# A change to a kernel

A Trainium2 kernel in Tile for eight cores. Each change is traced through the code before it is run; then its result is given, and at the end why.

## The inputs

From the reference program:

~~~python
kernel_name = 'mk_pixart_seq_d2_seqx_r4_8d52cf'
~~~

The reference program's inputs, by name, type and shape, before any split over the cores:

~~~text
x: bfloat16 [2, 1024, 256]
ctx_1024: bfloat16 [2, 154, 256]
cond_1024: bfloat16 [2, 256]
L0_xcond_Wq: bfloat16 [256, 256]
L0_xcond_bq: bfloat16 [256]
L0_xcond_Wkv: bfloat16 [256, 512]
L0_xcond_bkv: bfloat16 [512]
L0_xcond_Wp: bfloat16 [256, 256]
L0_xcond_bp: bfloat16 [256]
L0_xcond_Wss_q: bfloat16 [256, 512]
L0_xcond_bss_q: bfloat16 [512]
L0_xcond_Wss_kv: bfloat16 [256, 512]
L0_xcond_bss_kv: bfloat16 [512]
L1_xcond_ln_gamma: bfloat16 [256]
L1_xcond_ln_beta: bfloat16 [256]
L1_xcond_Wq: bfloat16 [256, 256]
L1_xcond_Wk: bfloat16 [256, 256]
L1_xcond_Wv: bfloat16 [256, 256]
L1_xcond_router_W: bfloat16 [768, 3]
L1_xcond_router_b: bfloat16 [3]
L1_xcond_e_w1: bfloat16 [3, 768, 512]
L1_xcond_e_b1: bfloat16 [3, 512]
L1_xcond_e_w2: bfloat16 [3, 512, 256]
L1_xcond_e_b2: bfloat16 [3, 256]
L1_xcond_gate_w1: bfloat16 [768, 256]
L1_xcond_gate_b1: bfloat16 [256]
L1_xcond_gate_w2: bfloat16 [256, 256]
L1_xcond_gate_b2: bfloat16 [256]
L1_xcond_out_w: bfloat16 [256, 256]
L1_xcond_out_b: bfloat16 [256]
~~~

## The kernel

This version passes the check below.

~~~python
import random
from contextlib import ExitStack
from concourse import bass, mybir
from concourse.libnrt import get_dma_mask_from_physical, ArmIdentity
from concourse.replica_groups import logical_to_physical_core_id
BF = mybir.dt.bfloat16
F32 = mybir.dt.float32
ACT = mybir.ActivationFunctionType
ALU = mybir.AluOpType
AX = mybir.AxisListType
EPS = 1e-5
PLAN = (0, 0.0, 0.3)
FLAG = lambda v: v > 0
NK, NR, HK = 154, 26, 77
def input_shard_spec():
    return {
        "x": ("core_a", ("core_b", "hbm"), None),
        "ctx_1024": ("core_a", None, None),
        "cond_1024": ("core_a", None),
    }
def kernel(tc, ins, outs):
    nc = tc.nc
    out = outs[0]
    x_d = ins["x"][0]
    ctx_d = ins["ctx_1024"][0]
    cond_d = ins["cond_1024"]
    I0 = {k[len("L0_xcond_"):]: v for k, v in ins.items() if k.startswith("L0_xcond_")}
    I1 = {k[len("L1_xcond_"):]: v for k, v in ins.items() if k.startswith("L1_xcond_")}
    with ExitStack() as es:
        cp = es.enter_context(tc.sbuf_pool(name="const", bufs=1))
        wk = es.enter_context(tc.sbuf_pool(name="work", bufs=2))
        pp = es.enter_context(tc.psum_pool(name="ps", bufs=3))
        def ct(shape, dt, name):
            return cp.tile(shape, dt, name=name)
        def pmm(shape, dt=F32):
            return pp.tile(shape, dt, name="mm", tag="mm", bufs=5)
        def psc():
            return pp.tile([128, 4, 128], F32, name="sc", tag="sc", bufs=3)
        V, A, P, T = nc.vector, nc.scalar, nc.gpsimd, nc.tensor
        def rows(v, n):
            return v.rearrange("(r c) -> r c", c=128)
        xt = ct([128, 2, 256], BF, "xt")
        ctx = ct([HK, 2, 256], BF, "ctx")
        rowsA = ct([10, 128], BF, "rowsA")
        rowsB = ct([20, 128], BF, "rowsB")
        brow = ct([128, 768], BF, "brow")
        eb2 = ct([128, 768], BF, "eb2")
        gb2 = ct([128, 256], BF, "gb2")
        ob = ct([128, 256], BF, "ob")
        rW = ct([128, 6, 3], BF, "rW")
        WA = ct([128, 4096], BF, "WA")
        P.dma_start(out=rowsA[0:2, :], in_=rows(cond_d[0], 2))
        P.dma_start(out=rowsA[6:10, :], in_=rows(I0["bss_kv"], 4))
        nc.sync.dma_start(out=ctx[:], in_=ctx_d.rearrange("(p j) c -> p j c", j=2))
        nc.sync.dma_start(out=xt[:], in_=x_d.rearrange("(t p) c -> p t c", p=128))
        def wload(src, name, kt, n, at=None):
            t = ct([128, kt, n], BF, name) if at is None else WA[:, at:at + kt * n].rearrange("p (k n) -> p k n", k=kt)
            nc.sync.dma_start(out=t if at is not None else t[:], in_=src.rearrange("(k p) n -> p k n", p=128))
            return t
        def rload(t, r, v, n):
            nc.sync.dma_start(out=t[r:r + n, :], in_=rows(v, n))
        def brload(c, v, eng=None):
            (eng or nc.sync).dma_start(out=brow[0:1, c:c + v.shape[0]], in_=v.rearrange("(o n) -> o n", o=1))
        ident = ct([128, 128], BF, "ident")
        V.memset(ident[:], 1.0)
        zt = ct([128, 256], BF, "zt")
        V.memset(zt[:], 0.0)
        ones = ct([128, 128], BF, "ones")
        V.memset(ones[:], 1.0)
        mask8 = ct([128, 8], F32, "mask8")
        V.memset(mask8[:], 1.0)
        blk = ct([128, 4], F32, "blk")
        V.memset(blk[:], 1.0)
        st9 = ct([128, 6, 9], F32, "st9")
        V.memset(st9[:], 0.0)
        addc = ct([128, 10], F32, "addc")
        V.memset(addc[:], 0.0)
        V.memset(st9[:, :, 8:9], 256 * EPS)
        V.memset(addc[:, 2:4], 1.0)
        V.memset(addc[:, 6:8], 1.0)
        vext = ct([128, 16, 17], BF, "vext")
        V.memset(vext[:, :, 16:17], 1.0)
        V.memset(brow[:], 0.0)
        hbT = ct([128, 128], BF, "hbT")
        V.memset(hbT[:], 0.0)
        ebase = ct([128, 3], F32, "ebase")
        V.memset(ebase[:], 2.718281828459045)
        rload(rowsA, 2, I0["bss_q"], 4)
        Wsskv = wload(I0["Wss_kv"], "Wsskv", 2, 512, 0)
        Wkv = wload(I0["Wkv"], "Wkv", 2, 512, 2048)
        Wssq = wload(I0["Wss_q"], "Wssq", 2, 512, 1024)
        rload(rowsB, 0, I0["bq"], 2)
        Wq0 = wload(I0["Wq"], "Wq0", 2, 256, 3072)
        Wk1 = wload(I1["Wk"], "Wk1", 2, 256, 3584)
        brload(512, I0["bkv"][256:512])
        Wq1 = wload(I1["Wq"], "Wq1", 2, 256)
        Wv1 = wload(I1["Wv"], "Wv1", 2, 256)
        Wp = wload(I0["Wp"], "Wp", 2, 256)
        Gw1 = wload(I1["gate_w1"], "Gw1", 6, 256)
        brload(0, I0["bp"])
        rload(rowsB, 2, I1["ln_gamma"], 2)
        W1 = [wload(I1["e_w1"][0], "W1_0", 6, 512)]
        rload(rowsB, 4, I1["ln_beta"], 2)
        rload(rowsB, 6, I1["gate_b1"], 2)
        nc.sync.dma_start(out=rowsB[8:20, :], in_=I1["e_b1"].rearrange("e (r c) -> (e r) c", c=128))
        W1.append(wload(I1["e_w1"][1], "W1_1", 6, 512))
        nc.sync.dma_start(out=rW[:], in_=I1["router_W"].rearrange("(k p) n -> p k n", p=128))
        W1.append(wload(I1["e_w1"][2], "W1_2", 6, 512))
        Gw2 = wload(I1["gate_w2"], "Gw2", 2, 256)
        bc = lambda v, n: v.rearrange("(o n) -> o n", o=1).to_broadcast([128, n])
        nc.sync.dma_start(out=gb2[:], in_=bc(I1["gate_b2"], 256))
        W2 = ct([128, 12, 256], BF, "W2")
        nc.sync.dma_start(out=W2[:], in_=I1["e_w2"].rearrange("e (k p) n -> p (e k) n", p=128))
        nc.sync.dma_start(out=eb2[:], in_=bc(I1["e_b2"].rearrange("e h -> (e h)"), 768))
        Wo = wload(I1["out_w"], "Wo", 2, 256)
        nc.sync.dma_start(out=ob[:], in_=bc(I1["out_b"], 256))
        P.affine_select(out=ident[:], in_=ident[:], pattern=[[-1, 128]], compare_op=ALU.is_equal, fill=0.0, base=0, channel_multiplier=1)
        P.affine_select(out=mask8[:], in_=mask8[:], pattern=[[-16, 8]], compare_op=ALU.is_ge, fill=0.0, base=0, channel_multiplier=1)
        mhalf = ct([128, 2], F32, "mhalf")
        P.memset(mhalf[:], -0.5)
        P.affine_select(out=mask8[:], in_=mask8[:], pattern=[[16, 8]], compare_op=ALU.is_ge, fill=0.0, base=15, channel_multiplier=-1)
        P.affine_select(out=blk[:], in_=blk[:], pattern=[[-32, 4]], compare_op=ALU.is_ge, fill=0.0, base=0, channel_multiplier=1)
        P.affine_select(out=blk[:], in_=blk[:], pattern=[[32, 4]], compare_op=ALU.is_ge, fill=0.0, base=NR - 1, channel_multiplier=-1)
        xkvR = ct([128, 2, 4, 32], BF, "xkvR")
        P.memset(xkvR[:], 0.0)
        krem = ct([128, 2, 8, 32], BF, "krem")
        vrem = ct([128, 4, 4, 17], BF, "vrem")
        P.memset(krem[:], 0.0)
        fl = [None]
        def fill(n, w=256):
            if fl[0] is None:
                fl[0] = pp.tile([128, 512], F32, name="fl", tag="sc", bufs=3)
            for _ in range(n):
                T.matmul(fl[0][:, 0:w], lhsT=ones[:], rhs=zt[:, 0:w], start=True, stop=True)
        def ln_stat(src, i, mv, n):
            V.bn_stats(out=st9[:n, i, 0:6], in_=src)
            V.bn_aggr(out=mv, in_=st9[:n, i, :])
        def ln_apply(dst, src, mv, rs, i, n):
            V.tensor_scalar(out=dst, in0=src, scalar1=mv[:n, i, 0:1], scalar2=rs[:n, i:i + 1], op0=ALU.subtract, op1=ALU.mult)
        mask128 = ct([128, 8, 128], BF, "mask128")
        kT = ct([128, 2, NK], BF, "kT")
        km = ct([128, 2, 8, 128], BF, "km")
        def mk_mask(j):
            if j < 4:
                A.activation(mask128[:, j, :], ones[:], ACT.Copy, scale=mask8[:, j:j + 1])
            else:
                P.tensor_scalar(out=mask128[:, j, :], in0=ones[:], scalar1=mask8[:, j:j + 1], scalar2=1.0, op0=ALU.mult, op1=ALU.mult)
        def mk_km(hg):
            m, q = hg // 2, hg % 2
            V.tensor_tensor(out=km[:, m, q * 4:q * 4 + 4, :], in0=kT[:, m, 0:128].unsqueeze(1).to_broadcast([128, 4, 128]), in1=mask128[:, q * 4:q * 4 + 4, :], op=ALU.mult)
        colsA = ct([128, 10], F32, "colsA")
        colsB = ct([128, 20], F32, "colsB")
        mvc = ct([128, 2, 2], F32, "mvc")
        rsc = ct([128, 2], F32, "rsc")
        mvx = ct([128, 2, 2], F32, "mvx")
        rsx = ct([128, 2], F32, "rsx")
        th = ct([128, 2], F32, "th")
        su = ct([128, 2], BF, "su")
        hk = ct([HK, 2, 256], BF, "hk")
        hx = ct([128, 2, 256], BF, "hx")
        anch = ct([128, 2], BF, "anch")
        ctxT = ct([128, 2, NK], BF, "ctxT")
        ss = ct([128, 2, 4], F32, "ss")
        xkvT = ct([128, 2, NK], BF, "xkvT")
        xqT = ct([128, 2, 256], BF, "xqT")
        qT = ct([128, 2, 256], BF, "qT")
        def mod_mm(W):
            pss = pmm([128, 4])
            for m in range(4):
                for k in range(2):
                    T.matmul(pss[:, m:m + 1], lhsT=W[:, k, m * 128:(m + 1) * 128], rhs=su[:, k:k + 1], start=(k == 0), stop=(k == 1))
            return pss
        def mod_add(w, pss):
            V.scalar_tensor_tensor(out=ss[:, w, :], in0=pss[:], scalar=0.5, in1=colsA[:, 2 + w * 4:6 + w * 4], op0=ALU.mult, op1=ALU.add)
        def front():
            fill(9)
            for j in range(3):
                mk_mask(j)
            for j in range(2):
                V.bn_stats(out=st9[:HK, j, 0:6], in_=ctx[:, j, :])
            for j in range(2):
                V.bn_aggr(out=mvc[:HK, j, :], in_=st9[:HK, j, :])
            P.tensor_tensor(out=rsc[:HK], in0=mvc[:HK, :, 1], in1=mhalf[:HK], op=ALU.pow)
            pC = pmm([128, 2, 2, 80], BF)
            for m in range(2):
                for j in range(2):
                    T.transpose(pC[:, m, j, 0:HK], ctx[:, j, m * 128:(m + 1) * 128], ident[:HK, :HK])
            fill(1)
            pA = pmm([128, 10], BF)
            T.transpose(pA[:], rowsA[:], ident[0:10, 0:10])
            fill(4)
            V.bn_stats(out=st9[:, 2, 0:6], in_=xt[:, 0, :])
            V.tensor_tensor(out=colsA[:], in0=pA[:], in1=addc[:], op=ALU.add)
            A.activation(th[:], colsA[:, 0:2], ACT.Tanh, scale=0.5)
            V.bn_stats(out=st9[:, 3, 0:6], in_=xt[:, 1, :])
            V.scalar_tensor_tensor(out=su[:], in0=th[:], scalar=1.0, in1=colsA[:, 0:2], op0=ALU.add, op1=ALU.mult)
            for j in range(2):
                V.bn_aggr(out=mvx[:, j, :], in_=st9[:, 2 + j, :])
            P.tensor_tensor(out=rsx[:], in0=mvx[:, :, 1], in1=mhalf[:], op=ALU.pow)
            A.copy(ctxT[:].rearrange("p m (j k) -> p m j k", j=2), pC[:, :, :, 0:HK])
            mk_mask(3)
            pss = mod_mm(Wsskv)
            fill(1)
            for j in range(2):
                ln_apply(hk[:, j, :], ctx[:, j, :], mvc, rsc, j, HK)
            mod_add(1, pss)
            pT = [pmm([128, 2, 80], BF) for _ in range(2)]
            for j in range(2):
                for m in range(2):
                    T.transpose(pT[m][:, j, 0:HK], hk[:, j, m * 128:(m + 1) * 128], ident[:HK, :HK])
                if j == 0:
                    fill(1, 64)
            v2 = lambda m: xkvT[:, m, :].rearrange("p (j k) -> p j k", j=2)
            A.activation(v2(1), pT[1][:, :, 0:HK], ACT.Identity, scale=ss[:, 1, 1:2], bias=ss[:, 1, 3:4])
            ln_apply(hx[:, 0, :], xt[:, 0, :], mvx, rsx, 0, 128)
            V.tensor_scalar(out=v2(0), in0=pT[0][:, :, 0:HK], scalar1=ss[:, 1, 0:1], scalar2=ss[:, 1, 2:3], op0=ALU.mult, op1=ALU.add)
            for j in range(4, 8):
                mk_mask(j)
            pss = mod_mm(Wssq)
            ln_apply(hx[:, 1, :], xt[:, 1, :], mvx, rsx, 1, 128)
            mod_add(0, pss)
            pK = [pmm([128, NK]) for _ in range(2)]
            for m in range(2):
                for k in range(2):
                    T.matmul(pK[m][:], lhsT=Wkv[:, k, m * 128:(m + 1) * 128], rhs=xkvT[:, k, :], start=(k == 0), stop=(k == 1))
            A.copy(kT[:, 0, :], pK[0][:])
            P.tensor_copy(xkvR[:, :, :, 0:NR], xkvT[:, :, 128:NK].unsqueeze(2).to_broadcast([128, 2, 4, NR]))
            pX = [pp.tile([128, 256], BF, name="pX", tag="sc", bufs=3) for _ in range(2)]
            for m in range(2):
                for t in range(2):
                    T.transpose(pX[m][:, t * 128:(t + 1) * 128], hx[:, t, m * 128:(m + 1) * 128], ident[:])
            A.activation(xqT[:, 1, :], pX[1][:], ACT.Identity, scale=ss[:, 0, 1:2], bias=ss[:, 0, 3:4])
            V.tensor_scalar(out=xqT[:, 0, :], in0=pX[0][:], scalar1=ss[:, 0, 0:1], scalar2=ss[:, 0, 2:3], op0=ALU.mult, op1=ALU.add)
            A.copy(kT[:, 1, :], pK[1][:])
            pB = pmm([128, 20], BF)
            T.transpose(pB[0:128, 0:2], rowsB[0:2, :], ident[0:2, 0:2])
            mk_km(0)
            V.tensor_copy(colsB[:, 0:2], pB[:, 0:2])
            fill(1)
            pQ = [pmm([128, 256]) for _ in range(2)]
            for m in range(2):
                for k in range(2):
                    T.matmul(pQ[m][:], lhsT=Wq0[:, k, m * 128:(m + 1) * 128], rhs=xqT[:, k, :], start=(k == 0), stop=(k == 1))
            V.tensor_scalar(out=qT[:, 0, :], in0=pQ[0][:], scalar1=colsB[:, 0:1], scalar2=None, op0=ALU.add)
            A.activation(qT[:, 1, :], pQ[1][:], ACT.Identity, bias=colsB[:, 1:2])
            pV = pmm([128, 256])
            for k in range(2):
                T.matmul(pV[:], lhsT=xkvT[:, k, 0:128], rhs=Wkv[:, k, 256:512], start=(k == 0), stop=False)
            T.matmul(pV[:], lhsT=ones[:], rhs=brow[:, 512:768], start=False, stop=True)
            A.copy(vext[:, :, 0:16], pV[:].rearrange("p (h d) -> p h d", d=16))
            for m in range(2):
                P.tensor_tensor(out=krem[:, m, :, 0:NR], in0=kT[:, m, 128:NK].unsqueeze(1).to_broadcast([128, 8, NR]), in1=mask8[:].unsqueeze(2).to_broadcast([128, 8, NR]), op=ALU.mult)
            P.tensor_copy(vrem[:, :, :, 16], blk[:].unsqueeze(1).to_broadcast([128, 4, 4]))
            P.tensor_copy(anch[:], colsA[:, 0:2])
            brload(256, I1["router_b"], P)
            fl[0] = None
        ops, sinks = [], []
        NOW = {"T": 16.5, "A": 17.0, "V": 16.45, "P": 18.7}
        class Bank:
            def __init__(self, shape, dt=F32, tag="mm"):
                self.shape, self.dt, self.tag, self.tile, self.left, self.end = shape, dt, tag, None, 0, 0.0
            def __getitem__(self, key):
                if self.tile is None:
                    self.tile = pp.tile(self.shape, self.dt, name="b" + self.tag, tag=self.tag, bufs=SLOTS[self.tag])
                return self.tile[key]
        SLOTS = {"sc": 3, "mm": 5}
        class Op:
            pass
        def op(eng, dur, fn, deps=(), banks=(), rel=0.0):
            o = Op()
            o.eng, o.dur, o.fn, o.deps, o.banks, o.rel, o.end, o.prio = eng, dur / 1000, fn, [d for d in deps if d], list(banks), rel, None, 0.0
            for b in o.banks:
                b.left += 1
            ops.append(o)
            return o
        def lat(a, b):
            if a.eng == b.eng:
                return {"V": 0.128, "P": 0.128, "T": 0.0, "A": 0.1}[a.eng]
            return 0.2 if a.eng == "T" else 0.18 if b.eng == "T" else 0.145
        def plan(seed, noise, look):
            rng = random.Random(seed)
            for o in ops:
                o.pr, o.end, o.p2 = o.prio, None, 0.0
            for o in reversed(ops):
                o.pr += o.dur
                for d in o.deps:
                    d.pr = max(d.pr, o.pr + lat(d, o))
            for o in ops:
                o.pr += noise * rng.gauss(0, 1)
            left, bend = {}, {}
            for o in ops:
                for b in o.banks:
                    left[b] = left.get(b, 0) + 1
            free, todo, order = dict(NOW), list(ops), []
            freed = {"sc": [0.0] * 3, "mm": [0.0] * 5}
            opened = set()
            while todo:
                best = {}
                for o in todo:
                    st = max(free[o.eng], o.rel)
                    for d in o.deps:
                        if d.end is None:
                            st = None
                            break
                        st = max(st, d.end + lat(d, o))
                    if st is None:
                        continue
                    ok = True
                    for b in o.banks:
                        if b not in opened:
                            if not freed[b.tag]:
                                ok = False
                                break
                            st = max(st, min(freed[b.tag]) + 0.2)
                    if ok:
                        best.setdefault(o.eng, []).append((st, o))
                pick = None
                for eng, c in best.items():
                    st, o = min(c, key=lambda x: x[0])
                    for st2, o2 in sorted(c, key=lambda x: -x[1].pr):
                        if o2.pr > o.pr + 0.3 and st2 < st + look * o.dur or st2 <= st + 0.05 and o2.pr > o.pr:
                            st, o = st2, o2
                            break
                    if pick is None or st < pick[0]:
                        pick = (st, o)
                if pick is None:
                    return None
                st, o = pick
                o.end = st + o.dur
                free[o.eng] = o.end
                for b in o.banks:
                    if b not in opened:
                        opened.add(b)
                        freed[b.tag].remove(min(freed[b.tag]))
                    left[b] -= 1
                    bend[b] = max(bend.get(b, 0.0), o.end)
                    if left[b] == 0:
                        freed[b.tag].append(bend[b])
                todo.remove(o)
                order.append((st, len(order), o))
            order.sort(key=lambda x: x[:2])
            return order, [o.end for o in sinks]
        def schedule():
            for _, _, o in plan(*PLAN)[0]:
                o.fn()
        def mmv(out, l, r, start, stop):
            T.matmul(out, lhsT=l, rhs=r, start=start, stop=stop, skip_group_check=True)
        C = 0.52
        PT = ct([128, 2, 16, 128], BF, "PT")
        PR = ct([128, 2, 4, 128], BF, "PR")
        okf = ct([128, 2, 32], BF, "okf")
        bad = ct([1, 1], mybir.dt.int32, "bad")
        cnt = ct([1, 1], F32, "cnt")
        K1T = ct([128, 2, NK], BF, "K1T")
        WqT = ct([128, 2, 2, 128], BF, "WqT")
        G = ct([128, 2, NK], BF, "G")
        V1 = ct([HK, 2, 256], BF, "V1")
        hb = ct([128, 14], BF, "hb")
        hbF = ct([128, 14], F32, "hbF")
        nxT = ct([128, 2, 256], BF, "nxT")
        x1 = ct([128, 2, 256], F32, "x1")
        OT = ct([128, 2, 256], BF, "OT")
        evT = ct([128, 2, 256], BF, "evT")
        pr = ct([128, 2, 3], F32, "pr")
        hT = ct([128, 2, 14, 128], BF, "hT")
        g = ct([128, 2, 256], F32, "g")
        tg = ct([128, 2, 256], F32, "tg")
        mine = [ct([128, 256], BF, f"mine{t}") for t in range(2)]
        toks = [slice(0, 128), slice(128, 256)]
        pO = [Bank([128, 16, 17]) for _ in range(2)]
        kmo = [None] + [op("V", 335, lambda hg=hg: mk_km(hg)) for hg in range(1, 4)]
        bV2 = Bank([128, 256])
        def f_v2():
            for k in range(2):
                mmv(bV2[:], xkvR[:, k, :, :], Wkv[:, k, 256:512], k == 0, False)
            mmv(bV2[:], ones[:], brow[:, 512:768], False, True)
        def f_vrem():
            V.tensor_tensor(out=vrem[:, :, :, 0:16], in0=bV2[:].rearrange("p (g j d) -> p g j d", g=4, j=4), in1=blk[:].unsqueeze(1).unsqueeze(3).to_broadcast([128, 4, 4, 16]), op=ALU.mult)
        v2o = op("T", 400, f_v2, banks=[bV2])
        vrem_o = op("V", 335, f_vrem, [v2o], [bV2])
        safe = [None]
        pvs = [None, None]
        prev_s = prev_e = None
        for i in range(10):
            t, hg = i // 5, i % 5
            b = Bank([128, 4, 128], tag="sc")
            def f_s(b=b, t=t, hg=hg):
                last = safe[0] is None
                for j in range(4):
                    if hg < 4:
                        mmv(b[:, j, :], km[:, hg // 2, (hg % 2) * 4 + j, :], qT[:, hg // 2, toks[t]], True, last)
                        row = ident[:, hg * 4 + j:hg * 4 + j + 1].to_broadcast([128, 128])
                    else:
                        mmv(b[:, j, :], krem[:, j // 2, (j % 2) * 4:(j % 2) * 4 + 4, :], qT[:, j // 2, toks[t]], True, last)
                        row = None if last else safe[1][:, j, :]
                    if not last:
                        mmv(b[:, j, :], row, safe[0][:, t, :], False, True)
            def f_e(b=b, t=t, hg=hg):
                A.activation(PT[:, t, hg * 4:hg * 4 + 4, :] if hg < 4 else PR[:, t], b[:], ACT.Exp, scale=0.25)
            def f_pv(t=t, hg=hg):
                for j in range(4):
                    if hg < 4:
                        h = hg * 4 + j
                        mmv(pO[t][:, h, :], PT[:, t, h, :], vext[:, h, :], h == 0, False)
                    else:
                        mmv(pO[t][:, j * 4:j * 4 + 4, :], PR[:, t, j, :], vrem[:, j], False, j == 3)
            so = op("T", 270, f_s, [prev_s, kmo[hg] if hg < 4 else None], [b])
            eo = op("A", 478, f_e, [so, prev_e], [b])
            pvs[t] = op("T", 75 if hg < 4 else 145, f_pv, [eo, pvs[t], vrem_o if hg == 4 else None], [pO[t]])
            prev_s, prev_e = so, eo
        bK1, bW, bG = Bank([128, 2, NK]), Bank([128, 2, 2, 128], BF), Bank([128, 2, NK])
        bV1 = [Bank([128, 256]) for _ in range(2)]
        bB = Bank([128, 20], BF)
        def f_k1():
            for m in range(2):
                for k in range(2):
                    mmv(bK1[:, m, :], Wk1[:, k, m * 128:(m + 1) * 128], ctxT[:, k, :], k == 0, k == 1)
        def f_w():
            for h in range(2):
                for f in range(2):
                    T.transpose(bW[:, h, f, :], Wq1[:, f, h * 128:(h + 1) * 128], ident[:])
        def f_g():
            for f in range(2):
                for h in range(2):
                    mmv(bG[:, f, :], WqT[:, h, f, :], K1T[:, h, :], h == 0, h == 1)
        def f_v1(j):
            for k in range(2):
                mmv(bV1[j][:HK], ctxT[:, k, j * HK:(j + 1) * HK], Wv1[:, k, :], k == 0, k == 1)
        o = op("T", 320, f_k1, banks=[bK1])
        k1o = op("V", 385, lambda: V.tensor_copy(K1T[:], bK1[:]), [o], [bK1])
        o = op("T", 266, f_w, banks=[bW])
        wqo = op("V", 331, lambda: V.tensor_copy(WqT[:], bW[:]), [o], [bW])
        o = op("T", 320, f_g, [k1o, wqo], [bG])
        go = op("V", 385, lambda: V.tensor_scalar(out=G[:], in0=bG[:], scalar1=1.0 / 16, scalar2=None, op0=ALU.mult), [o], [bG])
        v1o = []
        for j in range(2):
            o = op("T", 266, lambda j=j: f_v1(j), banks=[bV1[j]], rel=17.5)
            v1o.append(op("V", 331, lambda j=j: V.tensor_copy(V1[:, j, :], bV1[j][:HK]), [o], [bV1[j]]))
        o = op("T", 30, lambda: T.transpose(bB[:], rowsB[:], ident[0:20, 0:20]), banks=[bB], rel=20.6)
        cbo = op("V", 85, lambda: V.tensor_copy(colsB[:, 2:20], bB[:, 2:20]), [o], [bB])
        def w1(i, k):
            if i < 2:
                return Gw1[:, k, i * 128:(i + 1) * 128]
            return W1[(i - 2) // 4][:, k, ((i - 2) % 4) * 128:((i - 2) % 4 + 1) * 128]
        WREL = [19.6, 22.6, 24.0, 25.2]
        HREL = [22.6, 24.0, 25.2, 25.2]
        bA = Bank([128, 14])
        bH = Bank([14, 128], BF)
        def f_anch(r):
            for i in r:
                for k in range(2):
                    T.matmul(bA[:, i:i + 1], lhsT=w1(i, 4 + k), rhs=anch[:, k:k + 1], start=(k == 0), stop=(k == 1))
        o = None
        for q, r in enumerate((range(2), range(2, 6), range(6, 10), range(10, 14))):
            o = op("T", 52 * len(r), lambda r=r: f_anch(r), [o], [bA], rel=WREL[q])
        o = hbfo = op("V", 83, lambda: V.tensor_tensor(out=hbF[:], in0=bA[:], in1=colsB[:, 6:20], op=ALU.add), [o, cbo], [bA])
        o = op("P", 130, lambda: P.tensor_copy(hb[:], hbF[:]), [o])
        o = op("T", 70, lambda: T.transpose(bH[:], hb[:], ident[:]), [o], [bH])
        hbo = op("V", 131, lambda: V.tensor_copy(hbT[0:14, :], bH[:]), [o], [bH])
        nxo, evo, x1o, exps = [None] * 2, [None] * 2, [None] * 2, [None] * 2
        oks = []
        def post(t):
            tok = toks[t]
            rD = wk.tile([128, 16], F32, name="rD")
            O = wk.tile([128, 256], BF, name="O")
            mv = wk.tile([128, 1, 2], F32, name="mvn")
            rs = wk.tile([128, 1], F32, name="rsn")
            n1 = wk.tile([128, 256], BF, name="n1")
            nm = wk.tile([128, 1], F32, name="nm")
            P1 = wk.tile([128, NK], BF, name="P1")
            d1 = wk.tile([128, 1], F32, name="d1")
            P1T = wk.tile([HK, 2, 128], BF, name="P1T")
            px, bT = Bank([128, 256]), Bank([128, 2, 128], BF)
            bN = [Bank([128, 128], BF) for _ in range(2)]
            bS, bP = Bank([128, NK]), Bank([128, 2, 128], BF)
            bE = [Bank([128, 128]) for _ in range(2)]
            o = op("V", 165, lambda: V.reciprocal(rD[:], pO[t][:, :, 16]), [pvs[t]], [pO[t]])
            oks.append(op("P", 130, lambda: P.tensor_scalar(out=okf[:, t, 0:16], in0=rD[:], scalar1=1e-30, scalar2=None, op0=ALU.is_ge), [o]))
            oks.append(op("P", 130, lambda: P.tensor_scalar(out=okf[:, t, 16:32], in0=rD[:], scalar1=1e30, scalar2=None, op0=ALU.is_le), [o]))
            oo = op("V", 335, lambda: V.tensor_tensor(out=O[:].rearrange("p (h d) -> p h d", d=16), in0=pO[t][:, :, 0:16], in1=rD[:].unsqueeze(2).to_broadcast([128, 16, 16]), op=ALU.mult), [o], [pO[t]])
            def f_x():
                mmv(px[:], ident[:], xt[:, t, :], True, False)
                mmv(px[:], ones[:], brow[:, 0:256], False, False)
            xo = op("T", 266, f_x, [o], [px], rel=20.0)
            def f_t(src, dst):
                for m in range(2):
                    T.transpose(dst[:, m, :], src[:, m * 128:(m + 1) * 128], ident[:])
            o = op("T", 133, lambda: f_t(O, bT), [oo], [bT])
            o = op("V", 198, lambda: V.tensor_copy(OT[:, :, tok], bT[:]), [o], [bT])
            def f_wp():
                for k in range(2):
                    mmv(px[:], OT[:, k, tok], Wp[:, k, :], False, k == 1)
            o = op("T", 266, f_wp, [o, xo], [px])
            st = op("V", 331, lambda: V.bn_stats(out=st9[:, 4 + t, 0:6], in_=px[:]), [o], [px])
            ag = op("V", 78, lambda: V.bn_aggr(out=mv[:, 0, :], in_=st9[:, 4 + t, :]), [st])
            po = op("P", 505, lambda: P.tensor_tensor(out=rs[:], in0=mv[:, :, 1], in1=mhalf[:, 0:1], op=ALU.pow), [ag])
            x1o[t] = op("A", 264, lambda: A.copy(x1[:, t, :], px[:]), [st], [px])
            o = op("V", 323, lambda: ln_apply(n1[:], x1[:, t, :], mv, rs, 0, 128), [po, x1o[t]])
            n0 = op("T", 66, lambda: T.transpose(bN[0][:], n1[:, 0:128], ident[:]), [o], [bN[0]])
            n1o = op("T", 66, lambda: T.transpose(bN[1][:], n1[:, 128:256], ident[:]), [o], [bN[1]])
            a = op("V", 252, lambda: V.tensor_scalar(out=nxT[:, 0, tok], in0=bN[0][:], scalar1=colsB[:, 2:3], scalar2=colsB[:, 4:5], op0=ALU.mult, op1=ALU.add), [n0, cbo], [bN[0]])
            b = op("A", 344, lambda: A.activation(nxT[:, 1, tok], bN[1][:], ACT.Identity, scale=colsB[:, 3:4], bias=colsB[:, 5:6]), [n1o, cbo], [bN[1]])
            nxo[t] = [a, b]
            def f_s():
                for k in range(2):
                    mmv(bS[:], nxT[:, k, tok], G[:, k, :], k == 0, k == 1)
            o = op("T", 160, f_s, [a, b, go], [bS])
            o = op("V", 225, lambda: V.tensor_reduce(out=nm[:], in_=bS[:], axis=AX.X, op=ALU.max, negate=True), [o], [bS])
            exps[t] = o = op("A", 366, lambda: A.activation(P1[:], bS[:], ACT.Exp, bias=nm[:], accum_out=d1[:]), [o], [bS])
            o = op("V", 75, lambda: V.reciprocal(d1[:], d1[:]), [o])
            o = op("V", 169, lambda: V.tensor_scalar(out=P1[:], in0=P1[:], scalar1=d1[:], scalar2=None, op0=ALU.mult), [o])
            def f_p():
                for j in range(2):
                    T.transpose(bP[:HK, j, :], P1[:, j * HK:(j + 1) * HK], ident[:])
            o = op("T", 133, f_p, [o], [bP])
            po = op("V", 198, lambda: V.tensor_copy(P1T[:], bP[:HK]), [o], [bP])
            def f_ev(m):
                for j in range(2):
                    mmv(bE[m][:], V1[:, j, m * 128:(m + 1) * 128], P1T[:, j, :], j == 0, j == 1)
            e0 = op("T", 133, lambda: f_ev(0), [po] + v1o, [bE[0]])
            e1 = op("T", 133, lambda: f_ev(1), [po] + v1o, [bE[1]])
            evo[t] = [op("V", 198, lambda: V.tensor_copy(evT[:, 0, tok], bE[0][:]), [e0], [bE[0]]),
                      op("A", 158, lambda: A.copy(evT[:, 1, tok], bE[1][:]), [e1], [bE[1]])]
        post(0)
        post(1)
        bF = Bank([1, 64])
        o = op("T", 60, lambda: mmv(bF[:], ones[:, 0:1], okf[:].rearrange("p a b -> p (a b)"), True, True), oks, [bF])
        o = op("V", 130, lambda: V.tensor_reduce(out=cnt[:], in_=bF[:], axis=AX.X, op=ALU.add), [o], [bF])
        o = op("V", 70, lambda: V.tensor_scalar(out=bad[:], in0=cnt[:], scalar1=8191.5, scalar2=None, op0=ALU.is_lt), [o])
        o.prio = 9.0
        swo = op("A", 1283, lambda: None, [exps[0], exps[1]])
        def comb(k, tok):
            return nxT[:, k, tok] if k < 2 else evT[:, k - 2, tok]
        pro = [None, None]
        def router(t):
            tok = toks[t]
            bR = Bank([128, 3])
            nm = wk.tile([128, 1], F32, name="nmr")
            z = wk.tile([128, 3], F32, name="zr")
            ez = wk.tile([128, 3], F32, name="ez")
            d = wk.tile([128, 1], F32, name="dr")
            def f_r():
                T.matmul(bR[:], lhsT=ones[:], rhs=brow[:, 256:259], start=True, stop=False)
                for k in range(2):
                    T.matmul(bR[:], lhsT=anch[:, k:k + 1].to_broadcast([128, 128]), rhs=rW[:, 4 + k, :], start=False, stop=False)
                for k in range(4):
                    T.matmul(bR[:], lhsT=comb(k, tok), rhs=rW[:, k, :], start=False, stop=(k == 3))
            o = op("T", 180, f_r, evo[t] + nxo[t], [bR], rel=25.5)
            o = op("V", 68, lambda: V.tensor_reduce(out=nm[:], in_=bR[:], axis=AX.X, op=ALU.max), [o], [bR])
            o = op("V", 128, lambda: V.tensor_scalar(out=z[:], in0=bR[:], scalar1=nm[:], scalar2=None, op0=ALU.subtract), [o], [bR])
            o = op("P", 824, lambda: P.tensor_tensor(out=ez[:], in0=ebase[:], in1=z[:], op=ALU.pow), [o])
            o = op("V", 72, lambda: V.tensor_reduce(out=d[:], in_=ez[:], axis=AX.X, op=ALU.add), [o])
            o = op("V", 75, lambda: V.reciprocal(d[:], d[:]), [o])
            pro[t] = op("V", 131, lambda: V.tensor_scalar(out=pr[:, t, :], in0=ez[:], scalar1=d[:], scalar2=None, op0=ALU.mult), [o])
        hto = {}
        ACTB = {(0, 1), (0, 2), (1, 1), (1, 0), (1, 2)}
        prev_o = prev_c = prev_a = None
        for t in range(2):
            router(t)
            for b in range(4):
                n = 4 if b < 3 else 2
                bh = Bank([128, 4, 128], tag="sc")
                def f_o(bh=bh, t=t, b=b, n=n):
                    for j in range(n):
                        for k in range(2):
                            mmv(bh[:, j, :], w1(b * 4 + j, k), comb(k, toks[t]), j == 0 and k == 0, False)
                byact = (t, b) in ACTB
                def f_c(bh=bh, t=t, b=b, n=n, byact=byact):
                    if not byact:
                        mmv(bh[:, 0:n, :], hbT[:], ident[:, b * 4:b * 4 + n].unsqueeze(2).to_broadcast([128, n, 128]), False, False)
                    for j in range(n):
                        for k in range(2, 4):
                            mmv(bh[:, j, :], w1(b * 4 + j, k), comb(k, toks[t]), False, j == n - 1 and k == 3)
                def f_a(bh=bh, t=t, b=b, n=n, byact=byact):
                    if byact:
                        for j in range(n):
                            A.activation(hT[:, t, b * 4 + j, :], bh[:, j, :], ACT.Silu, bias=hbF[:, b * 4 + j:b * 4 + j + 1])
                        return
                    A.activation(hT[:, t, b * 4:b * 4 + n, :], bh[:, 0:n, :], ACT.Silu)
                prev_o = op("T", n * 133, f_o, nxo[t] + [prev_o], [bh], rel=HREL[b])
                prev_c = op("T", n * (133 if byact else 200), f_c, evo[t] + [prev_o, prev_c, None if byact else hbo], [bh], rel=HREL[b])
                prev_a = hto[t, b] = op("A", n * 251 if byact else (478 if n == 4 else 264), f_a, [prev_c, prev_a, swo, hbfo if byact else None], [bh])
        zg = ct([128, 2, 256], F32, "zg")
        xg = ct([128, 2, 256], F32, "xg")
        def second(t):
            bg, bt, bo = Bank([128, 256]), Bank([128, 2, 128], BF), Bank([128, 256])
            def f_g():
                for k in range(2):
                    mmv(bg[:], hT[:, t, k, :], Gw2[:, k, :], k == 0, k == 1)
            o = op("T", 266, f_g, [hto[t, 0]], [bg], rel=27.5)
            o = op("V", 335, lambda: V.tensor_tensor(out=zg[:, t, :], in0=bg[:], in1=gb2[:], op=ALU.add), [o], [bg])
            o = op("A", 306, lambda: A.activation(tg[:, t, :], zg[:, t, :], ACT.Tanh, scale=0.5), [o])
            gob = op("P", 363, lambda: P.tensor_scalar(out=g[:, t, :], in0=tg[:, t, :], scalar1=0.5, scalar2=0.5, op0=ALU.mult, op1=ALU.add), [o])
            og = wk.tile([128, 256], F32, name="og")
            o = op("P", 600, lambda: P.tensor_tensor(out=og[:], in0=g[:, t, :], in1=ob[:], op=ALU.mult), [gob], rel=31.0)
            xgo = op("P", 600, lambda: P.tensor_tensor(out=xg[:, t, :], in0=og[:], in1=x1[:, t, :], op=ALU.add), [o, x1o[t]])
            bm = [wk.tile([128, 256], F32, name=f"bm{e}") for e in range(3)]
            bt_ = [wk.tile([128, 256], F32, name=f"bt{e}") for e in range(3)]
            o = None
            for e in range(3):
                def f_bm(e=e):
                    if e == 0:
                        P.tensor_scalar(out=bm[0][:], in0=eb2[:, 0:256], scalar1=pr[:, t, 0:1], scalar2=1.0, op0=ALU.mult, op1=ALU.mult)
                    else:
                        P.tensor_scalar(out=bt_[e][:], in0=eb2[:, e * 256:(e + 1) * 256], scalar1=pr[:, t, e:e + 1], scalar2=1.0, op0=ALU.mult, op1=ALU.mult)
                        P.tensor_tensor(out=bm[e][:], in0=bt_[e][:], in1=bm[e - 1][:], op=ALU.add)
                o = op("P", 363 if e == 0 else 963, f_bm, [o, pro[t]], rel=29.5)
            acc = [wk.tile([128, 256], F32 if e < 2 else BF, name=f"acc{e}") for e in range(3)]
            prev = o
            for e in range(3):
                be = Bank([128, 256])
                def f_e(be=be, e=e, ks=range(4)):
                    for k in ks:
                        mmv(be[:], hT[:, t, 2 + 4 * e + k, :], W2[:, 4 * e + k, :], k == 0, k == 3)
                def f_acc(be=be, e=e):
                    V.scalar_tensor_tensor(out=acc[e][:], in0=be[:], scalar=pr[:, t, e:e + 1], in1=(acc[e - 1] if e else bm[2])[:], op0=ALU.mult, op1=ALU.add)
                o = op("T", 266, lambda f=f_e: f(ks=range(2)), [hto[t, e]], [be], rel=28.5)
                o = op("T", 266, lambda f=f_e: f(ks=range(2, 4)), [hto[t, e + 1], o], [be])
                prev = op("V", 396, f_acc, [o, prev, pro[t]], [be])
            def f_t():
                for m in range(2):
                    T.transpose(bt[:, m, :], acc[2][:, m * 128:(m + 1) * 128], ident[:])
            o = op("T", 133, f_t, [prev], [bt])
            rT = wk.tile([128, 2, 128], BF, name="rT")
            r = op("V", 198, lambda: V.tensor_copy(rT[:], bt[:]), [o], [bt])
            def f_po():
                for k in range(2):
                    mmv(bo[:], rT[:, k, :], Wo[:, k, :], k == 0, k == 1)
            o = op("T", 266, f_po, [r], [bo], rel=30.6)
            y = wk.tile([128, 256], F32, name="y")
            o = op("V", 335, lambda: V.tensor_tensor(out=y[:], in0=bo[:], in1=g[:, t, :], op=ALU.mult), [o, gob], [bo])
            def f_y():
                eng, dst = (P, mine[t]) if safe[0] is not None else (V, mine[t])
                eng.tensor_tensor(out=dst[:], in0=y[:], in1=xg[:, t, :], op=ALU.add)
            o = op("V", 335, f_y, [o, xgo])
            o.prio = 2.5 if t == 0 else 0.0
            sinks.append(o)
        second(0)
        second(1)
        E = mybir.EngineType
        with tc.manual_schedule(engines={E.PE, E.Activation, E.DVE, E.Pool}):
            front()
            schedule()
            flag = nc.values_load(bad[0:1, 0:1], engines=(E.PE, E.Activation, E.DVE, E.Pool), min_val=0, max_val=1)
        with tc.If(FLAG(flag), preferred_fallthrough_block=False):
            nmx = ct([128, 2, 16], BF, "nmx")
            nmT = ct([128, 2, 128], BF, "nmT")
            V.memset(nmT[:], 0.0)
            for t in range(2):
                for h in range(16):
                    bM = pmm([128, NK])
                    mmv(bM[:, 0:128], qT[:, h // 8, toks[t]], km[:, h // 8, h % 8, :], True, True)
                    mmv(bM[:, 128:NK], qT[:, h // 8, toks[t]], krem[:, h // 8, h % 8, 0:NR], True, True)
                    V.tensor_reduce(out=nmx[:, t, h:h + 1], in_=bM[:], axis=AX.X, op=ALU.max, negate=True)
                bT = pmm([16, 128], BF)
                T.transpose(bT[:], nmx[:, t, :], ident[:])
                V.tensor_copy(nmT[0:16, t, :], bT[:])
            rsel = ct([128, 4, 128], BF, "rsel")
            V.memset(rsel[:], 0.0)
            V.tensor_copy(rsel[:].rearrange("p j (d k) -> p j d k", d=4)[:, :, :, 0:NR], ident[:, 0:16].rearrange("p (j d) -> p j d", j=4).unsqueeze(3).to_broadcast([128, 4, 4, NR]))
            safe[:] = [nmT, rsel]
            for o in ops:
                for b in o.banks:
                    b.tile = None
            for o in ops:
                o.fn()
        every = [WA[:, t * 2048:t * 2048 + 2048].rearrange("p (r c) -> p r c", r=8) for t in range(2)]
        with tc.collective(replica_groups=[list(range(8))], shared_outs=every, sems=2) as cc:
            for arm in tc.SwitchCoreId([mybir.EngineType.Pool], n=256):
                base = arm.logical - arm.logical % 8
                rank = arm.logical % 8
                phys = lambda r: logical_to_physical_core_id(base + r, arm.node_id_4)
                if rank:
                    dst = ArmIdentity(phys(0), n=128).pa
                    for t in range(2):
                        cc.remote_dma(every[t][:, rank, :], mine[t][:], remote_sem=cc.sems[t], pid=dst.pnc, routing_id=dst.rid, dma_engine_mask=get_dma_mask_from_physical(int(arm) % 128, phys(0)))
                else:
                    cc.wait_entry_barrier(synchronizes=every)
                    n = sum(bin(get_dma_mask_from_physical(phys(r), int(arm) % 128)).count("1") for r in range(1, 8))
                    for t in range(2):
                        cc.wait_inc(cc.sems[t], n, acquire=[every[t]])
        ov = out.rearrange("b s c -> (b s) c").rearrange("(r t p) c -> t p r c", r=8, t=2)
        for t in range(2):
            nc.scalar.dma_start(out=ov[t, :, 0, :], in_=mine[t][:])
            nc.sync.dma_start(out=ov[t, :, 1:8, :], in_=every[t][:, 1:8, :])
~~~

## The check

Each version is built for the chip and then run in the instruction-level simulator with its race detector on. The run must end, and the outputs must be finite and agree with the reference within bounds. A version can fail by a data race, a semaphore race, a deadlock, NaN or inf, wrong values, a read of memory that it has not written, or a refusal by the build. The simulator fills memory that was never written with NaN and refuses most reads of bytes that still belong to an earlier tile. Tile gives a tile its slot at its first write; tiles of one tag take their slots in the order in which the code first writes them, while other ready work may be reordered; a deadlock over slots is found when the kernel is built. The race detector takes semaphore waits and drains, with what follows from them, as order. Queue order serves between TensorE's matmuls and transposes, except in the row-tile case below; on another engine it does not order a compute instruction's write after an earlier compute instruction's read, whatever the distance. It also counts as data races, when nothing orders them, two engines on one PSUM bank and 32-partition quadrant, reads included; two matmuls from different row tiles of one tiling mode into one bank and quadrant; and two Pool instructions in which different Q7 cores both read or both write the same 16 partitions, the cores being counted from each operand's start partition. A wait on an engine's compute instruction covers its earlier compute instructions. Most reads of SBUF or PSUM bytes last written under another tensor's name are refused, padding included.

## Change 1, to the kernel above

~~~diff
--- before.py
+++ after.py
@@ -42,11 +42,10 @@
         xt = ct([128, 2, 256], BF, "xt")
         ctx = ct([HK, 2, 256], BF, "ctx")
         rowsA = ct([10, 128], BF, "rowsA")
-        rowsB = ct([20, 128], BF, "rowsB")
+        rowsB = ct([26, 128], BF, "rowsB")
         brow = ct([128, 768], BF, "brow")
-        eb2 = ct([128, 768], BF, "eb2")
         gb2 = ct([128, 256], BF, "gb2")
-        ob = ct([128, 256], BF, "ob")
+        B2o = ct([4, 256], BF, "B2o")
         rW = ct([128, 6, 3], BF, "rW")
         WA = ct([128, 4096], BF, "WA")
         P.dma_start(out=rowsA[0:2, :], in_=rows(cond_d[0], 2))
@@ -83,7 +82,9 @@
         V.memset(brow[:], 0.0)
         hbT = ct([128, 128], BF, "hbT")
         V.memset(hbT[:], 0.0)
+        prb = ct([128, 2, 4], BF, "prb")
         ebase = ct([128, 3], F32, "ebase")
+        V.memset(prb[:], 1.0)
         V.memset(ebase[:], 2.718281828459045)
         rload(rowsA, 2, I0["bss_q"], 4)
         Wsskv = wload(I0["Wss_kv"], "Wsskv", 2, 512, 0)
@@ -103,6 +104,7 @@
         rload(rowsB, 4, I1["ln_beta"], 2)
         rload(rowsB, 6, I1["gate_b1"], 2)
         nc.sync.dma_start(out=rowsB[8:20, :], in_=I1["e_b1"].rearrange("e (r c) -> (e r) c", c=128))
+        nc.sync.dma_start(out=rowsB[20:26, :], in_=I1["e_b2"].rearrange("e (r c) -> (e r) c", c=128))
         W1.append(wload(I1["e_w1"][1], "W1_1", 6, 512))
         nc.sync.dma_start(out=rW[:], in_=I1["router_W"].rearrange("(k p) n -> p k n", p=128))
         W1.append(wload(I1["e_w1"][2], "W1_2", 6, 512))
@@ -111,9 +113,8 @@
         nc.sync.dma_start(out=gb2[:], in_=bc(I1["gate_b2"], 256))
         W2 = ct([128, 12, 256], BF, "W2")
         nc.sync.dma_start(out=W2[:], in_=I1["e_w2"].rearrange("e (k p) n -> p (e k) n", p=128))
-        nc.sync.dma_start(out=eb2[:], in_=bc(I1["e_b2"].rearrange("e h -> (e h)"), 768))
         Wo = wload(I1["out_w"], "Wo", 2, 256)
-        nc.sync.dma_start(out=ob[:], in_=bc(I1["out_b"], 256))
+        nc.sync.dma_start(out=B2o[3:4, :], in_=I1["out_b"].rearrange("(o n) -> o n", o=1))
         P.affine_select(out=ident[:], in_=ident[:], pattern=[[-1, 128]], compare_op=ALU.is_equal, fill=0.0, base=0, channel_multiplier=1)
         P.affine_select(out=mask8[:], in_=mask8[:], pattern=[[-16, 8]], compare_op=ALU.is_ge, fill=0.0, base=0, channel_multiplier=1)
         mhalf = ct([128, 2], F32, "mhalf")
@@ -410,7 +411,7 @@
             prev_s, prev_e = so, eo
         bK1, bW, bG = Bank([128, 2, NK]), Bank([128, 2, 2, 128], BF), Bank([128, 2, NK])
         bV1 = [Bank([128, 256]) for _ in range(2)]
-        bB = Bank([128, 20], BF)
+        bB = Bank([128, 26], BF)
         def f_k1():
             for m in range(2):
                 for k in range(2):
@@ -436,8 +437,18 @@
         for j in range(2):
             o = op("T", 266, lambda j=j: f_v1(j), banks=[bV1[j]], rel=17.5)
             v1o.append(op("V", 331, lambda j=j: V.tensor_copy(V1[:, j, :], bV1[j][:HK]), [o], [bV1[j]]))
-        o = op("T", 30, lambda: T.transpose(bB[:], rowsB[:], ident[0:20, 0:20]), banks=[bB], rel=20.6)
+        o = op("T", 30, lambda: T.transpose(bB[:], rowsB[:], ident[0:26, 0:26]), banks=[bB], rel=20.6)
         cbo = op("V", 85, lambda: V.tensor_copy(colsB[:, 2:20], bB[:, 2:20]), [o], [bB])
+        b2T = ct([128, 6], BF, "b2T")
+        o = op("V", 75, lambda: V.tensor_copy(b2T[:], bB[:, 20:26]), [o], [bB])
+        bB2 = Bank([3, 256])
+        def f_b2o():
+            for k in range(2):
+                mmv(bB2[:], b2T[:].rearrange("p (e k) -> p k e", k=2)[:, k, :], Wo[:, k, :], k == 0, k == 1)
+        o = op("T", 266, f_b2o, [o], [bB2], rel=30.0)
+        b2oo = op("V", 331, lambda: V.tensor_copy(B2o[0:3, :], bB2[:]), [o], [bB2])
+        prT = ct([4, 2, 128], BF, "prT")
+        prTo = [None, None]
         def w1(i, k):
             if i < 2:
                 return Gw1[:, k, i * 128:(i + 1) * 128]
@@ -552,6 +563,10 @@
             o = op("V", 72, lambda: V.tensor_reduce(out=d[:], in_=ez[:], axis=AX.X, op=ALU.add), [o])
             o = op("V", 75, lambda: V.reciprocal(d[:], d[:]), [o])
             pro[t] = op("V", 131, lambda: V.tensor_scalar(out=pr[:, t, :], in0=ez[:], scalar1=d[:], scalar2=None, op0=ALU.mult), [o])
+            bp = Bank([4, 128], BF)
+            o = op("P", 130, lambda: P.tensor_copy(prb[:, t, 0:3], pr[:, t, :]), [pro[t]])
+            o = op("T", 40, lambda: T.transpose(bp[:], prb[:, t, :], ident[:]), [o], [bp])
+            prTo[t] = op("V", 131, lambda: V.tensor_copy(prT[:, t, :], bp[:]), [o], [bp])
         hto = {}
         ACTB = {(0, 1), (0, 2), (1, 1), (1, 0), (1, 2)}
         prev_o = prev_c = prev_a = None
@@ -581,7 +596,6 @@
                 prev_c = op("T", n * (133 if byact else 200), f_c, evo[t] + [prev_o, prev_c, None if byact else hbo], [bh], rel=HREL[b])
                 prev_a = hto[t, b] = op("A", n * 251 if byact else (478 if n == 4 else 264), f_a, [prev_c, prev_a, swo, hbfo if byact else None], [bh])
         zg = ct([128, 2, 256], F32, "zg")
-        xg = ct([128, 2, 256], F32, "xg")
         def second(t):
             bg, bt, bo = Bank([128, 256]), Bank([128, 2, 128], BF), Bank([128, 256])
             def f_g():
@@ -591,29 +605,18 @@
             o = op("V", 335, lambda: V.tensor_tensor(out=zg[:, t, :], in0=bg[:], in1=gb2[:], op=ALU.add), [o], [bg])
             o = op("A", 306, lambda: A.activation(tg[:, t, :], zg[:, t, :], ACT.Tanh, scale=0.5), [o])
             gob = op("P", 363, lambda: P.tensor_scalar(out=g[:, t, :], in0=tg[:, t, :], scalar1=0.5, scalar2=0.5, op0=ALU.mult, op1=ALU.add), [o])
-            og = wk.tile([128, 256], F32, name="og")
-            o = op("P", 600, lambda: P.tensor_tensor(out=og[:], in0=g[:, t, :], in1=ob[:], op=ALU.mult), [gob], rel=31.0)
-            xgo = op("P", 600, lambda: P.tensor_tensor(out=xg[:, t, :], in0=og[:], in1=x1[:, t, :], op=ALU.add), [o, x1o[t]])
-            bm = [wk.tile([128, 256], F32, name=f"bm{e}") for e in range(3)]
-            bt_ = [wk.tile([128, 256], F32, name=f"bt{e}") for e in range(3)]
-            o = None
-            for e in range(3):
-                def f_bm(e=e):
-                    if e == 0:
-                        P.tensor_scalar(out=bm[0][:], in0=eb2[:, 0:256], scalar1=pr[:, t, 0:1], scalar2=1.0, op0=ALU.mult, op1=ALU.mult)
-                    else:
-                        P.tensor_scalar(out=bt_[e][:], in0=eb2[:, e * 256:(e + 1) * 256], scalar1=pr[:, t, e:e + 1], scalar2=1.0, op0=ALU.mult, op1=ALU.mult)
-                        P.tensor_tensor(out=bm[e][:], in0=bt_[e][:], in1=bm[e - 1][:], op=ALU.add)
-                o = op("P", 363 if e == 0 else 963, f_bm, [o, pro[t]], rel=29.5)
             acc = [wk.tile([128, 256], F32 if e < 2 else BF, name=f"acc{e}") for e in range(3)]
-            prev = o
+            prev = None
             for e in range(3):
                 be = Bank([128, 256])
                 def f_e(be=be, e=e, ks=range(4)):
                     for k in ks:
                         mmv(be[:], hT[:, t, 2 + 4 * e + k, :], W2[:, 4 * e + k, :], k == 0, k == 3)
                 def f_acc(be=be, e=e):
-                    V.scalar_tensor_tensor(out=acc[e][:], in0=be[:], scalar=pr[:, t, e:e + 1], in1=(acc[e - 1] if e else bm[2])[:], op0=ALU.mult, op1=ALU.add)
+                    if e == 0:
+                        V.tensor_scalar(out=acc[0][:], in0=be[:], scalar1=pr[:, t, 0:1], scalar2=None, op0=ALU.mult)
+                        return
+                    V.scalar_tensor_tensor(out=acc[e][:], in0=be[:], scalar=pr[:, t, e:e + 1], in1=acc[e - 1][:], op0=ALU.mult, op1=ALU.add)
                 o = op("T", 266, lambda f=f_e: f(ks=range(2)), [hto[t, e]], [be], rel=28.5)
                 o = op("T", 266, lambda f=f_e: f(ks=range(2, 4)), [hto[t, e + 1], o], [be])
                 prev = op("V", 396, f_acc, [o, prev, pro[t]], [be])
@@ -625,14 +628,15 @@
             r = op("V", 198, lambda: V.tensor_copy(rT[:], bt[:]), [o], [bt])
             def f_po():
                 for k in range(2):
-                    mmv(bo[:], rT[:, k, :], Wo[:, k, :], k == 0, k == 1)
-            o = op("T", 266, f_po, [r], [bo], rel=30.6)
+                    mmv(bo[:], rT[:, k, :], Wo[:, k, :], False, k == 1)
+            o = op("T", 131, lambda: mmv(bo[:], prT[:, t, :], B2o[:], True, False), [prTo[t], b2oo], [bo])
+            o = op("T", 266, f_po, [r, o], [bo], rel=30.6)
             y = wk.tile([128, 256], F32, name="y")
             o = op("V", 335, lambda: V.tensor_tensor(out=y[:], in0=bo[:], in1=g[:, t, :], op=ALU.mult), [o, gob], [bo])
             def f_y():
                 eng, dst = (P, mine[t]) if safe[0] is not None else (V, mine[t])
-                eng.tensor_tensor(out=dst[:], in0=y[:], in1=xg[:, t, :], op=ALU.add)
-            o = op("V", 335, f_y, [o, xgo])
+                eng.tensor_tensor(out=dst[:], in0=y[:], in1=x1[:, t, :], op=ALU.add)
+            o = op("V", 335, f_y, [o, x1o[t]])
             o.prio = 2.5 if t == 0 else 0.0
             sinks.append(o)
         second(0)
@@ -640,32 +644,34 @@
         E = mybir.EngineType
         with tc.manual_schedule(engines={E.PE, E.Activation, E.DVE, E.Pool}):
             front()
-            schedule()
-            flag = nc.values_load(bad[0:1, 0:1], engines=(E.PE, E.Activation, E.DVE, E.Pool), min_val=0, max_val=1)
-        with tc.If(FLAG(flag), preferred_fallthrough_block=False):
-            nmx = ct([128, 2, 16], BF, "nmx")
-            nmT = ct([128, 2, 128], BF, "nmT")
-            V.memset(nmT[:], 0.0)
-            for t in range(2):
-                for h in range(16):
-                    bM = pmm([128, NK])
-                    mmv(bM[:, 0:128], qT[:, h // 8, toks[t]], km[:, h // 8, h % 8, :], True, True)
-                    mmv(bM[:, 128:NK], qT[:, h // 8, toks[t]], krem[:, h // 8, h % 8, 0:NR], True, True)
-                    V.tensor_reduce(out=nmx[:, t, h:h + 1], in_=bM[:], axis=AX.X, op=ALU.max, negate=True)
-                bT = pmm([16, 128], BF)
-                T.transpose(bT[:], nmx[:, t, :], ident[:])
-                V.tensor_copy(nmT[0:16, t, :], bT[:])
-            rsel = ct([128, 4, 128], BF, "rsel")
-            V.memset(rsel[:], 0.0)
-            V.tensor_copy(rsel[:].rearrange("p j (d k) -> p j d k", d=4)[:, :, :, 0:NR], ident[:, 0:16].rearrange("p (j d) -> p j d", j=4).unsqueeze(3).to_broadcast([128, 4, 4, NR]))
-            safe[:] = [nmT, rsel]
-            for o in ops:
-                for b in o.banks:
-                    b.tile = None
-            for o in ops:
-                o.fn()
-        every = [WA[:, t * 2048:t * 2048 + 2048].rearrange("p (r c) -> p r c", r=8) for t in range(2)]
+        everyb = [ct([128, 8, 256], BF, f"every{t}") for t in range(2)]
+        every = [e[:] for e in everyb]
         with tc.collective(replica_groups=[list(range(8))], shared_outs=every, sems=2) as cc:
+            with tc.manual_schedule(engines={E.PE, E.Activation, E.DVE, E.Pool}):
+                schedule()
+                flag = nc.values_load(bad[0:1, 0:1], engines=(E.PE, E.Activation, E.DVE, E.Pool), min_val=0, max_val=1)
+            with tc.If(FLAG(flag), preferred_fallthrough_block=False):
+                nmx = ct([128, 2, 16], BF, "nmx")
+                nmT = ct([128, 2, 128], BF, "nmT")
+                V.memset(nmT[:], 0.0)
+                for t in range(2):
+                    for h in range(16):
+                        bM = pmm([128, NK])
+                        mmv(bM[:, 0:128], qT[:, h // 8, toks[t]], km[:, h // 8, h % 8, :], True, True)
+                        mmv(bM[:, 128:NK], qT[:, h // 8, toks[t]], krem[:, h // 8, h % 8, 0:NR], True, True)
+                        V.tensor_reduce(out=nmx[:, t, h:h + 1], in_=bM[:], axis=AX.X, op=ALU.max, negate=True)
+                    bT = pmm([16, 128], BF)
+                    T.transpose(bT[:], nmx[:, t, :], ident[:])
+                    V.tensor_copy(nmT[0:16, t, :], bT[:])
+                rsel = ct([128, 4, 128], BF, "rsel")
+                V.memset(rsel[:], 0.0)
+                V.tensor_copy(rsel[:].rearrange("p j (d k) -> p j d k", d=4)[:, :, :, 0:NR], ident[:, 0:16].rearrange("p (j d) -> p j d", j=4).unsqueeze(3).to_broadcast([128, 4, 4, NR]))
+                safe[:] = [nmT, rsel]
+                for o in ops:
+                    for b in o.banks:
+                        b.tile = None
+                for o in ops:
+                    o.fn()
             for arm in tc.SwitchCoreId([mybir.EngineType.Pool], n=256):
                 base = arm.logical - arm.logical % 8
                 rank = arm.logical % 8
~~~

### Trace

1. The diff, hunk by hunk:
   - `rowsB` grows from 20 to 26 rows. `eb2` and `ob` go, and `B2o` [4,256] comes.
   - `prb` [128,2,4] is new, memset to 1.0 on VectorE.
   - One DMA fills `rowsB[20:26]` from `e_b2`. The `eb2` and `ob` broadcast loads are replaced by a one-row load into `B2o[3:4]`.
   - `bB` widens to 26 columns and its transpose uses `ident[0:26, 0:26]`.
   - `b2T`, `bB2` [3,256], `B2o[0:3]` and `prT` [4,2,128] are new, with their ops.
   - The router gains a Pool copy into `prb`, a transpose into `bp` [4,128] and a copy into `prT`.
   - `second` loses `xg`, `og`, `bm` and `bt_`. `acc[0]` becomes a plain scale, `bo` starts with a K=4 matmul, and `f_y` adds `x1`.
   - `every` becomes two own tiles, `every0` and `every1`, instead of views of `WA`. The collective now opens before `schedule()` and encloses the `If`.

2. Bias rows. `e_b2` is [3,256], and with c=128 the index r is 0 or 1, so row 20+2e+r holds half r of expert e. That is 6 rows, 20 to 25. `rowsB` rows 0:2, 2:4, 4:6, 6:8, 8:20 and 20:26 are all loaded, so no row is missing for `T.transpose(bB[:], rowsB[:], ...)`. The bf16 output has 26 columns, an even count, so the Trainium skill's rule on 2-byte transposes writing two slots at a time is met. `colsB[:, 2:20]` keeps its meaning.

3. `b2T` as the stationary operand. `"p (e k) -> p k e"` at k takes columns k, 2+k, 4+k, which is half k of experts 0, 1 and 2. Against `Wo[:, k, :]` this sums over both halves, so `bB2` [3,256] is b2·Wo. It takes 1 KiB of fp32, inside one bank. VectorE copies PSUM partitions 0 to 2 into SBUF `B2o[0:3]`, which is legal. `B2o[3:4]` comes from the `out_b` DMA, and a DMA may start at partition 3. All four rows are written before the K=4 matmul.

4. `prT`. `V.memset(prb[:], 1.0)` writes all four columns, and Pool overwrites 0:3 from SBUF `pr`, so it touches no PSUM. Column 3 stays 1. The transpose gives [4,128], copied to `prT[:, t, :]`. The `bo` group is then sum of pr_e·(b2_e Wo), plus `out_b`, plus acc·Wo. Multiplied by g and added to x1, this is the old formula. The bf16 rounding of the probabilities touches only the bias term, so this part leaves the values correct.

5. Does `bo` lose its first term? The first matmul is `mmv(bo[:], prT..., True, False)` over 128 partitions by 256 columns, and `f_po` then uses False for both k. The new op is a dependency of `f_po` through `[r, o]`, so the bits are set before the adds. Could K=4 and K=128 count as different row tiles of one mode? Both operands start at partition 0, and the full-height matmul is not another 32-row tile of the same mode. The suspicion closes on that start partition.

6. Slots of tag "mm", five of them. In list order `bB2` opens and closes next to itself, `bp` does the same, and `bo` opens after `bt` has been read. In planned order `bo` may open early, but it needs `b2oo`, which follows an op with `rel=30.0`, and `prTo[t]`, which follows `evo[t]`. So each `bo` comes after its own `post` chain. With both `bo` banks held, three slots remain for `be`, `bt` and `bg`. The `be` banks wait for `hto`, whose `bh` banks have tag "sc", and for the `acc` chain served in e order. No cycle is seen. A full greedy plan cannot be run by hand, but a `None` from `plan` looks unlikely.

7. Pool and removed waits. `og`, `bm`, `bt_` and `xg` had their readers only in the removed ops and in `f_acc` and `f_y`, and both were rewritten. `acc[0]` now takes `scalar1=pr[:, t, 0:1]` with `pro[t]` still in its deps. `x1o[t]` replaces `xgo` for the ScalarE write of `x1`. Space: `every` adds 8192 bytes per partition. The removed work tiles alone give back 7 × 1024 × 2 = 14336, so the total falls.

8. Collective. Earlier entry lets peers write into rank 0 while rank 0 still computes. Does anything local read or write those bytes? With `WA` the weights would be at risk, but the dedicated `every0` and `every1` have no local user before the final DMA. Rank 0 runs `cc.wait_entry_barrier(synchronizes=every)` and then `cc.wait_inc(cc.sems[t], n, acquire=[every[t]])`. The increments, mask bits summed over ranks 1 to 7, are as before. How the builder treats an `If` inside a collective is not printed.

9. Who writes `every` before the last read? The writer is `cc.remote_dma(every[t][:, rank, :], mine[t][:], ...)`, executed only under `if rank:`, with destination `phys(0)`. Rank 0's memory therefore receives slots 1 to 7. For rank 1, a middle rank 4 and rank 7, nothing is ever sent to them, and no memset or local DMA touches `every0` or `every1`.

10. The reader is `nc.sync.dma_start(out=ov[t, :, 1:8, :], in_=every[t][:, 1:8, :])`. It stands outside the `SwitchCoreId` arms, so all eight cores execute it. Before the change the bytes on cores 1 to 7 were `WA[:, t*2048+256 : t*2048+2048]`. `Wsskv` (0 to 1023), `Wssq` (1024 to 2047), `Wkv` (2048 to 3071), `Wq0` (3072 to 3583) and `Wk1` (3584 to 4095) fill all of these. They were finite weights, useless but written. Now the same read on cores 1 to 7 covers 7 × 256 bf16 per partition per t that nobody wrote. The simulator holds NaN there, and the DMA copies it into `out`.

11. Does this matter if only core 0's result is compared? The values on cores 1 to 7 were already wrong before the change, so comparison cannot cover them. Finiteness is a separate test, and NaN on the way counts as well. Whether it looks at cores 1 to 7 is not printed. On the printed lines NaN reaches their output tensors on every schedule.

12. Weighing. The bias algebra, the PSUM groups and the space all close. Slots and the collective's new nesting remain small risks. The NaN from unwritten `every` on seven cores is certain on every schedule; the only doubt is whether the check looks at those cores. The forecast is NaN in an output, with a pass possible if only core 0 is examined.

Verdict before the run: it produces NaN or inf (chance of passing: 36 in 100).

### Result

The version read memory that it had not written, or went out of bounds.

~~~text
concourse.bass_interp.WorkerFailure: Worker process crashed during simulation: 4 (exit code 1), 5 (exit code 1)
Worker 4 raised RuntimeError: Attempt to read data for sbuf tensor every0_391 (id: 119) accessed memory that's uninitialized
(The other workers' errors are in this exception's `raised`, and on stderr.)
~~~

## Trying a fix

Steps 9 and 10 found it: `every0_391` is the first tile of `everyb`, workers 4 and 5 are senders, and the output DMA is its only reader there. A local write before `tc.collective` supplies the bytes on every core, keeps the early opening, and `every1` needs the same.

~~~diff
--- before.py
+++ after.py
@@ -128,4 +128,7 @@
         vrem = ct([128, 4, 4, 17], BF, "vrem")
         P.memset(krem[:], 0.0)
+        everyb = [ct([128, 8, 256], BF, f"every{t}") for t in range(2)]
+        for t in range(2):
+            P.memset(everyb[t][:], 0.0)
         fl = [None]
         def fill(n, w=256):
@@ -645,5 +648,4 @@
         with tc.manual_schedule(engines={E.PE, E.Activation, E.DVE, E.Pool}):
             front()
-        everyb = [ct([128, 8, 256], BF, f"every{t}") for t in range(2)]
         every = [e[:] for e in everyb]
         with tc.collective(replica_groups=[list(range(8))], shared_outs=every, sems=2) as cc:
~~~

Both tiles are written in full on every core before the collective opens, so cores 1 to 7 copy zeros and no unwritten bytes. Space is unchanged. The new risk is on rank 0, where the memsets must precede the peers' writes; they are earlier accesses of `shared_outs`, as the uses of `WA` were, and the entry barrier should order them. The `If` inside the collective could still hide a second fault, a smaller risk since the build succeeded. Chance of passing: 83 in 100.

The patched version passed the check.

The run confirms that a local write of both tiles ahead of the collective is enough; the patched version was not run on a chip. It removes the read of unwritten bytes and gives up no part of the change, at the cost of two Pool memsets. Cores 1 to 7 now copy zeros, not results, into the `out` rows of slots 1 to 7. The memsets change nothing in the gathered result of core 0, so they serve only to satisfy the check. Limiting that read to core 0 is another place to mend, untested.

## Why change 1 failed

The rule comes from the stated check and the message: most reads of memory never written are refused, this output DMA's read of SBUF included, on each core by itself. Before the change the weight loads into `WA` had protected the output DMA on cores 1 to 7; on core 0 the peers fill the slots that it reads. On a chip (not run), core 0 reads slots that its peers filled, under the acquired waits; cores 1 to 7 would only copy stale SBUF bytes into rows whose values the check cannot compare with the reference, since the kernel before the change put weights there and passed. So only the checker objects.

The trace in hindsight. Steps 9 and 10 reached the cause. Step 10, "the DMA copies it into `out`", is false: the message shows the read itself refused, so no NaN reached `out`. Step 11's "NaN reaches their output tensors on every schedule", step 12's forecast of NaN in an output and the verdict's class of failure repeat that error. Step 11's doubt is settled: cores 1 to 7 are simulated under the read check. Step 8 left the `If` inside the collective open and step 6 left the greedy plan unrun; the patched version keeps both and passes, as it does with the K=4 matmul of step 5.

To carry over. When a receive buffer moves from reused, already written memory to its own tile, list for each core who writes it before every read that this core executes. A gather to one core does not by itself write the other cores' copies.
